# A change to a kernel

A Trainium2 kernel in raw Bass. Each change is traced through the code before it is run; then its result is given, and at the end why.

## The inputs

From the reference program:

~~~python
kernel_name = 'mk_conv_seq_d1_conv_nchw256_r4_8e952e'
~~~

The reference program's inputs, by name, type and shape:

~~~text
x: float32 [32, 64, 16, 16]
L0_conv_dw0_w: float32 [64, 1, 3, 3]
L0_conv_dw0_s: float32 [64]
L0_conv_dw0_b: float32 [64]
L0_conv_f0_w1: float32 [128, 64, 1, 1]
L0_conv_f0_s1: float32 [128]
L0_conv_f0_b1: float32 [128]
L0_conv_f0_w2: float32 [64, 128, 1, 1]
L0_conv_f0_s2: float32 [64]
L0_conv_f0_b2: float32 [64]
L0_conv_wq: float32 [64, 64]
L0_conv_wkv: float32 [128, 64]
L0_conv_pos: float32 [1, 49, 64]
L0_conv_scale_p: float32 [1, 1, 64]
L0_conv_dwc_w: float32 [16, 1, 5, 5]
L0_conv_dwc_b: float32 [16]
L0_conv_proj_w: float32 [64, 64]
L0_conv_proj_b: float32 [64]
L0_conv_dw1_w: float32 [64, 1, 3, 3]
L0_conv_dw1_s: float32 [64]
L0_conv_dw1_b: float32 [64]
L0_conv_f1_w1: float32 [128, 64, 1, 1]
L0_conv_f1_s1: float32 [128]
L0_conv_f1_b1: float32 [128]
L0_conv_f1_w2: float32 [64, 128, 1, 1]
L0_conv_f1_s2: float32 [64]
L0_conv_f1_b2: float32 [64]
~~~

## The kernel

This version passes the check below.

~~~python
from contextlib import ExitStack
import numpy as np
import concourse.bass as bass
from concourse import mybir
F32 = mybir.dt.float32
ALU = mybir.AluOpType
ACT = mybir.ActivationFunctionType
AX_X = mybir.AxisListType.X
B, C, HW, HID = 32, 64, 16, 128
NH, HD, WR = 4, 16, 7
PX = HW * HW
NG = 8
GP = 2
GC = GP * PX
TOK = WR * HW
NT = 5
TC = 2 * C
PITCH = HW + 1
PROWS = 2 * HW + 1
PADDED = 3 + (PROWS + 2) * PITCH
EPS = 1e-6
CONSTS = [("ident", 128), ("mask_band", 128), ("mask_bot", 128), ("bot_sel", 64), ("head_mask", 64),
          ("win_band", 3), ("win_bot", 6), ("pos_sel", 256), ("pad_sel", 256), ("s1", WR * 35)]
WEIGHTS = [("dw0w", 9), ("dw0s", 1), ("dw0b", 1), ("dw1w", 9), ("dw1s", 1), ("dw1b", 1),
           ("f0b1", 1), ("f0s1", 1), ("f0b2", 1), ("f0s2", 1), ("f1b1", 1), ("f1s1", 1), ("f1b2", 1), ("f1s2", 1),
           ("scale", 1), ("dwcb", 1), ("projb", 1), ("dwcw", 16), ("pos", 64),
           ("w1_0", 128), ("w1_1", 128), ("w2_0", 128), ("w2_1", 128), ("wqk", 128), ("wv", 128), ("proj", 128)]
def columns(table):
    at, out = 0, {}
    for name, n in table:
        out[name] = (at, at + n)
        at += n
    return out, at
CCOL, CTOT = columns(CONSTS)
WCOL, WTOT = columns(WEIGHTS)
def shape_constants():
    c = np.zeros((128, CTOT), np.float32)
    def put(name):
        a, b = CCOL[name]
        return c[:, a:b]
    put("ident")[:] = np.eye(128)
    tok = np.arange(128)
    band_ok = tok < TOK
    wx = np.minimum(tok % HW // WR, 2)
    n_band = tok // HW * WR + tok % HW - WR * wx
    pair, low = tok // 64, tok % 64
    bot_ok = low >= 32
    n_bot = (low // HW - 2) * WR + tok % HW - WR * wx
    same = wx[:, None] == wx[None]
    put("mask_band")[:] = same & band_ok[:, None] & band_ok[None]
    put("mask_bot")[:] = same & bot_ok[:, None] & bot_ok[None] & (pair[:, None] == pair[None])
    real = np.flatnonzero(bot_ok)
    put("bot_sel")[real, np.arange(64)] = 1
    put("head_mask")[:] = (tok[:, None] % C // HD) == (np.arange(C)[None] % NH)
    put("win_band")[:] = (wx[:, None] == np.arange(3)[None]) & band_ok[:, None]
    for j in range(2):
        put("win_bot")[:, 3 * j:3 * j + 3] = (wx[:, None] == np.arange(3)[None]) & (bot_ok & (pair == j))[:, None]
    for k, (n_of, ok) in enumerate([(n_band, band_ok), (n_bot, bot_ok)]):
        for p in np.flatnonzero(ok):
            put("pos_sel")[n_of[p], 128 * k + p] = 1
            for n in range(WR * WR):
                if (wx[p] == 2 and n % WR >= 2) or (k == 1 and n // WR >= 2):
                    put("pad_sel")[n, 128 * k + p] = 1
    s1 = put("s1").reshape(128, WR, 35)
    for dy in range(5):
        for dx in range(5):
            for y_out in range(WR):
                y_in = y_out + dy - 2
                if 0 <= y_in < WR:
                    s1[dy * 5 + dx, y_out, y_in * 5 + dx] = 1
    s2 = np.zeros((35, HW, TOK), np.float32)
    for y in range(WR):
        for dx in range(5):
            for x_out in range(HW):
                x_in = x_out + dx - 2
                if 0 <= x_in < HW and min(x_in // WR, 2) == min(x_out // WR, 2):
                    s2[y * 5 + dx, x_out, y * HW + x_in] = 1
    return c, s2.reshape(35, HW * TOK)
class Count:
    def __init__(self, sem):
        self.sem, self.n = sem, 0
    def mark(self, ins):
        ins.then_inc(self.sem, 1)
        self.n += 1
        return self.n
def window_block_kernel(nc, x, weights, consts, s2_in, out):
    PE_TAPS = [[0, 2], [0, 2, 6]]
    TAPS = [[t for t in range(9) if t not in PE_TAPS[s]] for s in range(2)]
    x_v = x.rearrange("(g j a) c h w -> g (a c) j (h w)", j=GP, a=2)
    out_v = out.rearrange("(g j a) c h w -> g (a c) j (h w)", j=GP, a=2)
    with ExitStack() as ctx:
        def sb(name, *shape):
            return ctx.enter_context(nc.sbuf_tensor(name, list(shape), F32))
        def sem(name):
            return ctx.enter_context(nc.semaphore(name))
        ps = ctx.enter_context(nc.psum_tensor("ps", [128, 8 * 512], F32))
        def bank(k, n=1):
            return ps[:, 512 * k:512 * (k + n)]
        P_DW, P_H, P_QK, P_V = 0, 1, 3, 6
        cst = sb("cst", 128, CTOT)
        wts = sb("wts", 128, WTOT)
        s2 = sb("s2", 35, HW * TOK)
        def cc(name, p=128):
            a, b = CCOL[name]
            return cst[0:p, a:b]
        def ww(name, p=128):
            a, b = WCOL[name]
            return wts[0:p, a:b]
        ident = cc("ident")
        xin = sb("xin", 128, NG, GC)
        xp = sb("xp", 128, 2, PADDED)
        acc = sb("acc", 128, 2, PROWS * HW)
        x1 = sb("x1", 128, 2, GC)
        hid = sb("hid", 128, 2, 2, GC)
        x2 = sb("x2", 128, NG, GC)
        dwf = sb("dwf", 128, 2, 9)
        diag = sb("diag", 128, 5, 128)
        w1s = sb("w1s", 128, 2, 128)
        w2s = sb("w2s", 64, 2, 128)
        w1t = sb("w1t", 128, 2, 2, 128)
        w2t = sb("w2t", 128, 2, C)
        wqks = sb("wqks", 128, 128)
        wqk = sb("wqk_bd", 128, 4, C)
        wv = sb("wv_bd", 128, 2, C)
        projt = sb("projt", 128, 2, C)
        projc = sb("projc", 128, 1)
        sp = sb("sp", 128, 12)
        inv = sb("inv", 128, 1)
        dinv = sb("dinv", 64, 64)
        ones = sb("ones", 64, 128)
        bc = sb("bc", 128, C)
        etile = sb("etile", 128, 2, C)
        pose = sb("pose", 128, NT, 2, C)
        kpad = sb("kpad", 49, 6, C)
        kpn = sb("kpn", 49, 4)
        padrhs = sb("padrhs", 49, 8, C)
        tqk = sb("tqk", 128, 2, NT, 2 * TC)
        kraw = sb("kraw", 128, NT, TC)
        sq = sb("sq", 128, NT, 2 * TC)
        t3 = sb("t3", 128, 2, NT, 2 * TC)
        s6 = sb("s6", 128, NT, 2 * TC)
        nrm = sb("nrm", 128, 4, 20)
        foc = sb("foc", 128, 2, 20)
        kf = sb("kf", 128, NT, TC)
        vband = sb("vband", 128, NG, 8, C)
        vbot = sb("vbot", 128, NG, 2, C)
        vmb = sb("vmb", 128, 3, 8, C)
        vmt = sb("vmt", 128, 6, 2, C)
        kv = sb("kv", 128, 18, C)
        prod = sb("prod", 128, NT, TC)
        den = sb("den", 128, 5, 40)
        q2 = sb("q2", 128, NT, TC)
        qt = sb("qt", 128, GP, PX)
        y = sb("y", 128, NG, GC)
        rrow = sb("rrow", 35, WR, HD)
        tband = sb("tband", TOK, HD, TOK)
        tbot = sb("tbot", 128, HD, 64)
        fmband = sb("fmband", TOK, NG * 8, C)
        fmbot = kv[0:64, 0:NG * 2, :]
        w_in, c_in, s2_arrived = sem("w_in"), sem("c_in"), sem("s2_arrived")
        x_in = [sem(f"x_in{g}") for g in range(NG)]
        zeroed = sem("zeroed")
        xp_ready, dw_ps, x1_ready = sem("xp_ready"), sem("dw_ps"), sem("x1_ready")
        h_ps, h_ready, f_ps, res_ready = sem("h_ps"), sem("h_ready"), sem("f_ps"), sem("res_ready")
        qk_ps, v_ps, tq_ready, kraw_ready, tk_ready = sem("qk_ps"), sem("v_ps"), sem("tq_ready"), sem("kraw_ready"), sem("tk_ready")
        krelu_ready = sem("krelu_ready")
        sq_ready, t3_ready, s6_ready = sem("sq_ready"), sem("t3_ready"), sem("s6_ready")
        ratio_ready, foc_ready, kf_ready = sem("ratio_ready"), sem("foc_ready"), sem("kf_ready")
        v_ready, vm_ready = sem("v_ready"), sem("vm_ready")
        kv_ps, kv_ready, ks_ps, prod_ready, q2_ready = sem("kv_ps"), sem("kv_ready"), sem("ks_ps"), sem("prod_ready"), sem("q2_ready")
        qt_ps, qt_ready, y_ps, y_ready = sem("qt_ps"), sem("qt_ready"), sem("y_ps"), sem("y_ready")
        fm_ps, fm_act, fm_dve = sem("fm_ps"), sem("fm_act"), sem("fm_dve")
        tp_ps, ysum_ready, pj_ps = sem("tp_ps"), sem("ysum_ready"), sem("pj_ps")
        stored = sem("stored")
        act_set, pe_set, dve_set = sem("act_set"), sem("pe_set"), sem("dve_set")
        dve_step = sem("dve_step")
        NFM = 10
        block = ctx.enter_context(nc.Block())
        def padded(m):
            v = xp[:, m % 2, 1 + PITCH:1 + PITCH + GP * (HW + 1) * PITCH]
            return v.rearrange("p (j h w) -> p j h w", j=GP, w=PITCH)[:, :, 0:HW, 0:HW]
        def tap_rows(m, tap):
            dy, dx = tap // 3 - 1, tap % 3 - 1
            at = 1 + (1 + dy) * PITCH + dx
            return xp[:, m % 2, at:at + PROWS * PITCH].rearrange("p (r w) -> p r w", w=PITCH)[:, :, 0:HW]
        def fm_chunk(c):
            if c < 8:
                src = ps[0:TOK, 512 * c:512 * c + 512].rearrange("p (d s h) -> p s d h", d=2, h=NH)
                dst = fmband[:, :, 8 * c:8 * c + 8].rearrange("p s (d h) -> p s d h", h=NH)
            else:
                src = ps[0:64, 512 * (c - 8):512 * (c - 8) + 512].rearrange("p (d s h) -> p s d h", d=8, h=NH)
                dst = fmbot[:, :, 32 * (c - 8):32 * (c - 8) + 32].rearrange("p s (d h) -> p s d h", h=NH)
            return src, dst
        def take_fm(eng, c):
            eng.wait_ge(fm_ps, c + 1)
            src, dst = fm_chunk(c)
            if c % 2:
                eng.activation(dst, src, ACT.Copy).then_inc(fm_act, 1)
            else:
                eng.tensor_copy(dst, src).then_inc(fm_dve, 1)
        def shifted(m, tap):
            dy, dx = tap // 3 - 1, tap % 3 - 1
            at = 1 + (1 + dy) * PITCH + dx
            full = xp[:, m % 2, :]
            return bass.AP(full.tensor, full.offset + at, [list(full.ap[0]), [(HW + 1) * PITCH, GP], [PITCH, HW], [1, HW]])
        @block.sync
        def _(eng):
            eng.dma_start(wts[:, :], weights).then_inc(w_in, 16)
            for g in range(NG):
                eng.dma_start(xin[:, g, :].rearrange("p (j n) -> p j n", j=GP), x_v[g]).then_inc(x_in[g], 16)
            for g in range(NG):
                eng.wait_ge(res_ready, NG + g + 1)
                eng.dma_start(out_v[g], xin[:, g, :].rearrange("p (j n) -> p j n", j=GP)).then_inc(stored, 16)
            eng.wait_ge(stored, 16 * NG)
        @block.gpsimd
        def _(eng):
            eng.memset(xp[:, :, :], 0.0).then_inc(zeroed, 1)
            eng.memset(w1t[:, :, :, :], 0.0).then_inc(zeroed, 1)
            eng.memset(wqk[:, :, :], 0.0).then_inc(zeroed, 1)
            eng.memset(wv[:, :, :], 0.0).then_inc(zeroed, 1)
            eng.memset(projt[:, :, :], 0.0).then_inc(zeroed, 1)
            eng.memset(ones[:, :], 1.0).then_inc(zeroed, 1)
            eng.memset(tbot[:, :, :], 0.0).then_inc(zeroed, 1)
            eng.wait_ge(c_in, 16)
            eng.wait_ge(dve_set, 8)
            for g in range(NG):
                eng.wait_ge(krelu_ready, g + 1)
                if g >= 2:
                    eng.wait_ge(t3_ready, g - 1)
                    eng.wait_ge(sq_ready, g - 1)
                eng.tensor_tensor(tqk[:, g % 2, :, TC:2 * TC].rearrange("p t (a c) -> p t a c", a=2),
                                  kraw[:, :, :].rearrange("p t (a c) -> p t a c", a=2),
                                  etile[:, :, :].unsqueeze(1).broadcast_to([128, NT, 2, C]), ALU.add).then_inc(tk_ready, 1)
                eng.wait_ge(v_ready, 2 * (g + 1))
                if g >= 1:
                    eng.wait_ge(kv_ps, g)
                for w in range(3):
                    eng.tensor_scalar(vmb[:, w, :, :], vband[:, g, :, :], cc("win_band")[:, w:w + 1], 0.0,
                                      ALU.mult, ALU.add)
                for w in range(6):
                    last = eng.tensor_scalar(vmt[:, w, :, :], vbot[:, g, :, :], cc("win_bot")[:, w:w + 1], 0.0,
                                             ALU.mult, ALU.add)
                last.then_inc(vm_ready, 1)
                eng.wait_ge(sq_ready, g + 1)
                eng.wait_ge(tk_ready, g + 1)
                if g >= 2:
                    eng.wait_ge(q2_ready, g - 1)
                eng.tensor_tensor(t3[:, g % 2, :, :], sq[:, :, :], tqk[:, g % 2, :, :], ALU.mult).then_inc(t3_ready, 1)
        @block.scalar
        def _(eng):
            eng.dma_start(cst[:, :], consts).then_inc(c_in, 16)
            eng.dma_start(s2[:, :], s2_in).then_inc(s2_arrived, 16)
            eng.wait_ge(dve_set, 1)
            eng.activation(sp[:, 1:2], sp[:, 0:1], ACT.Exp, scale=-1.0).then_inc(act_set, 1)
            eng.wait_ge(dve_set, 2)
            eng.activation(sp[:, 3:4], sp[:, 2:3], ACT.Ln).then_inc(act_set, 1)
            eng.wait_ge(dve_set, 10)
            eng.activation(kpn[:, 2:3], kpn[:, 3:4], ACT.Sqrt).then_inc(act_set, 1)
            def pad(g):
                eng.wait_ge(x_in[g], 16)
                if g == 0:
                    eng.wait_ge(zeroed, 1)
                if g >= 2:
                    eng.wait_ge(x1_ready, g - 1)
                    eng.wait_ge(dw_ps, g - 1)
                eng.activation(padded(g), xin[:, g, :].rearrange("p (j h w) -> p j h w", j=GP, h=HW),
                               ACT.Copy).then_inc(xp_ready, 1)
            def hidden(m):
                s = m // NG
                for a in range(2):
                    eng.wait_ge(h_ps, 2 * m + a + 1)
                    if m >= 2 and a == 0:
                        eng.wait_ge(f_ps, m - 1)
                    eng.activation(hid[:, m % 2, a, :], bank(P_H + a), ACT.Relu,
                                   bias=ww(f"f{s}b1")).then_inc(h_ready, 1)
            def take_v(g):
                eng.wait_ge(v_ps, g + 1)
                eng.activation(vband[:, g, :, :], ps[:, 512 * P_V:512 * P_V + 512].rearrange("p (s c) -> p s c", c=C),
                               ACT.Copy).then_inc(v_ready, 1)
                eng.activation(vbot[:, g, :, :], ps[:, 512 * P_V + 512:512 * P_V + 640].rearrange("p (s c) -> p s c", c=C),
                               ACT.Copy).then_inc(v_ready, 1)
            def relu_k(g):
                eng.wait_ge(kraw_ready, g + 1)
                eng.activation(kraw[:, :, :], kraw[:, :, :], ACT.Relu).then_inc(krelu_ready, 1)
            def squares(g):
                eng.wait_ge(tq_ready, g + 1)
                eng.wait_ge(tk_ready, g + 1)
                if g >= 1:
                    eng.wait_ge(t3_ready, g)
                    eng.wait_ge(ratio_ready, g)
                eng.activation(sq[:, :, :], tqk[:, g % 2, :, :], ACT.Square).then_inc(sq_ready, 1)
            def sixth(g):
                eng.wait_ge(t3_ready, g + 1)
                eng.activation(s6[:, :, :], t3[:, g % 2, :, :], ACT.Square).then_inc(s6_ready, 1)
            def ratio(g):
                eng.wait_ge(ratio_ready, g + 1)
                eng.activation(foc[:, g % 2, :], nrm[:, 3, :], ACT.Sqrt).then_inc(foc_ready, 1)
            def take_qt(g):
                eng.wait_ge(qt_ps, g + 1)
                eng.activation(qt[:, :, :], bank(P_V).rearrange("p (j n) -> p j n", j=GP), ACT.Copy).then_inc(qt_ready, 1)
            def take_y(g):
                eng.wait_ge(y_ps, g + 1)
                eng.activation(y[:, g, :], bank(P_V + 1), ACT.Copy).then_inc(y_ready, 1)
            pad(0)
            for n in range(NG + 1):
                if n + 1 < NG:
                    pad(n + 1)
                g = n - 1
                if g >= 0:
                    take_v(g)
                    relu_k(g)
                    squares(g)
                if n < NG:
                    hidden(n)
                if g >= 0:
                    sixth(g)
                    ratio(g)
                    take_qt(g)
                    take_y(g)
            for c in range(1, NFM, 2):
                take_fm(eng, c)
            for g in range(NG):
                hidden(NG + g)
        @block.tensor
        def _(eng):
            st = Count(pe_set)
            eng.wait_ge(c_in, 16)
            eng.wait_ge(w_in, 16)
            eng.wait_ge(dve_set, 3)
            for s in range(2):
                last = eng.transpose(ps[:, 128 * s:128 * s + 128], w1s[:, s, :], ident)
            for s in range(2):
                last = eng.transpose(ps[:, 256 + 64 * s:320 + 64 * s], w2s[:, s, :], cc("ident", 64)[:, 0:64])
            st.mark(last)
            eng.transpose(ps[:, 512:576], ww("wv", 64), cc("ident", 64)[:, 0:64])
            st.mark(eng.transpose(ps[:, 576:640], ww("proj", 64), cc("ident", 64)[:, 0:64]))
            eng.wait_ge(dve_set, 4)
            st.mark(eng.matmul(ps[:, 1024:1025], projt[:, :, :].rearrange("p a c -> p (a c)"), ww("dwcb"),
                               start=True, stop=True))
            eng.wait_ge(dve_set, 5)
            eng.transpose(ps[:, 1536:1664], wqks[:, :], ident)
            eng.wait_ge(zeroed, 6)
            st.mark(eng.matmul(ps[:, 2048:2112], ones[:, :], dinv[:, :], start=True, stop=True))
            for y_out in range(WR):
                last = eng.matmul(ps[0:35, 2560 + HD * y_out:2576 + HD * y_out],
                                  cc("s1", 25)[:, 35 * y_out:35 * y_out + 35], ww("dwcw", 25), start=True, stop=True)
            st.mark(last)
            eng.wait_ge(dve_set, 6)
            for k in range(2):
                last = eng.matmul(ps[:, 3072 + 64 * k:3136 + 64 * k], cc("pos_sel", 49)[:, 128 * k:128 * k + 128],
                                  kpad[:, 0, :], start=True, stop=True)
            st.mark(last)
            eng.wait_ge(s2_arrived, 16)
            eng.wait_ge(dve_set, 7)
            for x_out in range(HW):
                o = 512 * (x_out // 4) + 112 * (x_out % 4)
                last = eng.matmul(ps[0:TOK, o:o + 112], s2[:, TOK * x_out:TOK * x_out + TOK],
                                  rrow[:, :, :].rearrange("p y d -> p (y d)"), start=True, stop=True)
            st.mark(last)
            eng.wait_ge(dve_set, 12)
            def conv(m):
                s, g = divmod(m, NG)
                eng.wait_ge(xp_ready, m + 1)
                if m >= 1:
                    eng.wait_ge(res_ready, m)
                taps = PE_TAPS[s]
                for i, tap in enumerate(taps):
                    last = eng.matmul(bank(P_DW), diag[:, 2 * s + i, :], shifted(m, tap), start=(i == 0), stop=(i == len(taps) - 1))
                last.then_inc(dw_ps, 1)
            def ffn1(m):
                s = m // NG
                eng.wait_ge(x1_ready, m + 1)
                if m >= 1:
                    eng.wait_ge(h_ready, 2 * m)
                for a in range(2):
                    eng.matmul(bank(P_H + a), w1t[:, s, a, :], x1[:, m % 2, :], start=True, stop=True).then_inc(h_ps, 1)
            def ffn2(m):
                s = m // NG
                for a in range(2):
                    eng.wait_ge(h_ready, 2 * m + a + 1)
                    last = eng.matmul(ps[64 * a:64 * a + 64, 0:512], w2t[:, s, :], hid[:, m % 2, a, :], start=True, stop=True)
                last.then_inc(f_ps, 1)
            def by_token(g, o, w, n):
                for t in range(4):
                    at = PX * (t % 2) + TOK * (t // 2)
                    eng.matmul(ps[:, o + n * t:o + n * t + n], x2[:, g, at:at + 128], w, start=True, stop=True)
                for j in range(GP):
                    at = PX * j + PX - 64
                    last = eng.matmul(ps[64 * j:64 * j + 64, o + 4 * n:o + 5 * n], x2[:, g, at:at + 64], w,
                                      start=True, stop=True)
                return last
            def project_qk(g):
                eng.wait_ge(res_ready, g + 1)
                if g >= 1:
                    eng.wait_ge(kv_ready, g)
                by_token(g, 512 * P_QK, wqk[:, :, :].rearrange("p s c -> p (s c)"), 2 * TC).then_inc(qk_ps, 1)
            def project_v(g):
                if g >= 1:
                    eng.wait_ge(y_ready, g)
                by_token(g, 512 * P_V, wv[:, :, :].rearrange("p s c -> p (s c)"), TC).then_inc(v_ps, 1)
            def key_value(g):
                eng.wait_ge(kf_ready, g + 1)
                eng.wait_ge(vm_ready, g + 1)
                for t in range(4):
                    b, j = divmod(t, 2)
                    for a in range(2):
                        o = 512 * (P_QK + j) + 192 * b
                        eng.matmul(ps[64 * a:64 * a + 64, o:o + 192], kf[:, t, 64 * a:64 * a + 64],
                                   vmb[:, :, 2 * t + a, :], start=True, stop=True)
                for a in range(2):
                    o = 512 * (P_QK + 2)
                    last = eng.matmul(ps[64 * a:64 * a + 64, o:o + 384], kf[:, 4, 64 * a:64 * a + 64],
                                      vmt[:, :, a, :], start=True, stop=True)
                last.then_inc(kv_ps, 1)
            def key_sum(g):
                eng.wait_ge(v_ready, 2 * (g + 1))
                o = 512 * P_V
                eng.matmul(ps[:, o:o + 512], cc("mask_band"), kf[:, 0:4, :].rearrange("p t c -> p (t c)"), start=True, stop=False)
                eng.matmul(ps[:, o:o + 512], cc("pad_sel", 49)[:, 0:128], padrhs[:, :, :].rearrange("p s c -> p (s c)"),
                           start=False, stop=True)
                eng.matmul(ps[:, o + 512:o + 640], cc("mask_bot"), kf[:, 4, :], start=True, stop=False)
                eng.matmul(ps[:, o + 512:o + 640], cc("pad_sel", 49)[:, 128:256],
                           padrhs[:, 0:2, :].rearrange("p s c -> p (s c)"), start=False, stop=True).then_inc(ks_ps, 1)
            def turn_q(g):
                eng.wait_ge(q2_ready, g + 1)
                v = bank(P_V).rearrange("p (j n) -> p j n", j=GP)
                for t in range(4):
                    b, j = divmod(t, 2)
                    eng.transpose(v[:, j, TOK * b:TOK * b + TOK], q2[0:TOK, t, :], cc("ident", TOK)[:, 0:TOK])
                eng.matmul(v[:, :, PX - 32:PX], q2[:, 4, :], cc("bot_sel"), start=True, stop=True).then_inc(qt_ps, 1)
            def attend(g):
                eng.wait_ge(kv_ready, g + 1)
                eng.wait_ge(qt_ready, g + 1)
                for j in range(GP):
                    for wy in range(3):
                        for wx in range(3):
                            slot = 8 * 0 + (6 * j + 3 * wy + wx if wy < 2 else 12 + 3 * j + wx)
                            ry, rx = slice(WR * wy, min(WR * wy + WR, HW)), slice(WR * wx, min(WR * wx + WR, HW))
                            for a in range(2):
                                p = slice(64 * a, 64 * a + 64)
                                src = qt[p, j, :].rearrange("p (h w) -> p h w", w=HW)[:, ry, rx]
                                dst = ps[p, 512 * (P_V + 1) + PX * j:512 * (P_V + 1) + PX * j + PX]
                                dst = dst.rearrange("p (h w) -> p h w", w=HW)[:, ry, rx]
                                last = eng.matmul(dst, kv[p, slot, :], src, start=True, stop=True)
                last.then_inc(y_ps, 1)
            for n in range(NG + 1):
                g = n - 1
                if n < NG:
                    conv(n)
                if g >= 0:
                    project_v(g)
                    project_qk(g)
                if n < NG:
                    ffn1(n)
                    ffn2(n)
                if g >= 0:
                    key_value(g)
                    key_sum(g)
                    turn_q(g)
                    attend(g)
            eng.wait_ge(y_ready, NG)
            for c in range(8):
                for d in range(2):
                    dc = 2 * c + d
                    last = eng.matmul(ps[0:TOK, 512 * c + 256 * d:512 * c + 256 * d + 256], tband[:, dc, :],
                                      vband[0:TOK, :, :, NH * dc:NH * dc + NH].rearrange("p g s h -> p (g s) h"),
                                      start=True, stop=True)
                last.then_inc(fm_ps, 1)
            for c in range(2):
                eng.wait_ge((fm_dve, fm_act)[c], 1)
                for d in range(8):
                    dc = 8 * c + d
                    last = eng.matmul(ps[0:64, 512 * c + 64 * d:512 * c + 64 * d + 64], tbot[:, dc, :],
                                      vbot[:, :, :, NH * dc:NH * dc + NH].rearrange("p g s h -> p (g s) h"),
                                      start=True, stop=True)
                last.then_inc(fm_ps, 1)
            def turn_fm(g):
                eng.wait_ge(fm_dve, NFM // 2)
                eng.wait_ge(fm_act, NFM // 2)
                if g >= 2:
                    eng.wait_ge(ysum_ready, g - 1)
                v = bank(3 + g % 2).rearrange("p (j n) -> p j n", j=GP)
                for t in range(4):
                    b, j = divmod(t, 2)
                    s = 8 * g + 2 * t
                    eng.transpose(v[:, j, TOK * b:TOK * b + TOK], fmband[:, s:s + 2, :].rearrange("p s c -> p (s c)"),
                                  cc("ident", TOK)[:, 0:TOK])
                eng.transpose(v[:, :, PX - 32:PX], fmbot[:, 2 * g:2 * g + 2, :].rearrange("p s c -> p (s c)"),
                              cc("ident", 64)[:, 0:64]).then_inc(tp_ps, 1)
            def project(g):
                eng.wait_ge(ysum_ready, g + 1)
                if g >= 2:
                    eng.wait_ge(xp_ready, NG + g - 1)
                eng.matmul(bank(5 + g % 2), projt[:, :, :].rearrange("p a c -> p (a c)"), y[:, g, :],
                           start=True, stop=True).then_inc(pj_ps, 1)
            turn_fm(0)
            project(0)
            for g in range(NG):
                if g + 1 < NG:
                    turn_fm(g + 1)
                conv(NG + g)
                if g + 1 < NG:
                    project(g + 1)
                ffn1(NG + g)
                ffn2(NG + g)
        @block.vector
        def _(eng):
            st, step = Count(dve_set), Count(dve_step)
            def link(ins):
                eng.wait_ge(dve_step, step.mark(ins))
            eng.wait_ge(w_in, 16)
            link(eng.tensor_scalar(sp[:, 4:5], ww("scale"), -1.0, None, ALU.mult))
            st.mark(eng.tensor_tensor(sp[:, 0:1], ww("scale"), sp[:, 4:5], ALU.max))
            for s in range(2):
                link(eng.tensor_scalar(dwf[:, s, :], ww(f"dw{s}w"), ww(f"dw{s}s"), None, ALU.mult))
                link(eng.tensor_scalar(dwf[:, s, 4:5], dwf[:, s, 4:5], 1.0, None, ALU.add))
                eng.tensor_scalar(w1s[:, s, :], ww(f"w1_{s}"), ww(f"f{s}s1"), None, ALU.mult)
                last = eng.tensor_scalar(w2s[:, s, :], ww(f"w2_{s}", 64), ww(f"f{s}s2", 64), None, ALU.mult)
            link(last)
            eng.wait_ge(act_set, 1)
            st.mark(eng.tensor_scalar(sp[:, 2:3], sp[:, 1:2], 1.0, None, ALU.add))
            eng.wait_ge(dve_set, 2)
            st.mark(eng.tensor_scalar(sp[:, 5:6], sp[:, 2:3], 1.0, None, ALU.subtract))
            eng.wait_ge(dve_set, 3)
            link(eng.tensor_scalar(sp[:, 6:7], sp[:, 5:6], 0.0, None, ALU.is_equal))
            link(eng.tensor_tensor(sp[:, 5:6], sp[:, 5:6], sp[:, 6:7], ALU.add))
            link(eng.reciprocal(sp[:, 5:6], sp[:, 5:6]))
            link(eng.tensor_tensor(sp[:, 5:6], sp[:, 5:6], sp[:, 1:2], ALU.mult))
            eng.wait_ge(act_set, 2)
            link(eng.tensor_tensor(sp[:, 6:7], sp[:, 3:4], sp[:, 6:7], ALU.add))
            link(eng.tensor_tensor(sp[:, 6:7], sp[:, 6:7], sp[:, 5:6], ALU.mult))
            link(eng.scalar_tensor_tensor(sp[:, 7:8], ww("scale"), 0.0, sp[:, 6:7], ALU.max, ALU.add))
            link(eng.reciprocal(inv[:, :], sp[:, 7:8]))
            eng.wait_ge(pe_set, 2)
            eng.wait_ge(zeroed, 7)
            for a in range(2):
                p = slice(64 * a, 64 * a + 64)
                for s in range(2):
                    eng.tensor_copy(w1t[p, s, a, :], ps[p, 128 * s:128 * s + 128])
                eng.tensor_copy(wv[p, a, :], ps[p, 512:576])
                eng.tensor_copy(projt[p, a, :], ps[p, 576:640])
            st.mark(eng.tensor_copy(w2t[:, :, :], ps[:, 256:384].rearrange("p (s c) -> p s c", s=2)))
            eng.tensor_scalar(wqks[:, :], ww("wqk"), inv[:, 0:1], None, ALU.mult)
            st.mark(eng.tensor_scalar(dinv[:, :], cc("ident", 64)[:, 0:64], inv[0:64, 0:1], None, ALU.mult))
            eng.wait_ge(pe_set, 4)
            eng.tensor_tensor(projc[:, :], ps[:, 1024:1025], ww("projb"), ALU.add)
            for a in range(2):
                p = slice(64 * a, 64 * a + 64)
                eng.tensor_copy(wqk[p, a:a + 3:2, :], ps[p, 1536:1664].rearrange("p (s c) -> p s c", s=2))
            link(eng.tensor_copy(bc[:, :], ps[:, 2048:2112]))
            st.mark(eng.tensor_tensor(kpad[:, 0, :], ww("pos", 49), bc[0:49, :], ALU.mult))
            eng.wait_ge(pe_set, 5)
            st.mark(eng.tensor_copy(rrow[:, :, :], ps[0:35, 2560:2560 + WR * HD].rearrange("p (y d) -> p y d", d=HD)))
            for a in range(2):
                last = eng.tensor_scalar(etile[:, a, :], bc[:, :], EPS, None, ALU.mult)
            st.mark(last)
            eng.wait_ge(dve_set, 8)
            link(eng.tensor_scalar(kpad[:, 1, :], ww("pos", 49), 0.0, EPS, ALU.max, ALU.add))
            st.mark(eng.tensor_tensor(kpad[:, 2, :], kpad[:, 1, :], bc[0:49, :], ALU.mult))
            eng.wait_ge(dve_set, 9)
            link(eng.tensor_tensor(kpad[:, 3, :], kpad[:, 2, :], kpad[:, 2, :], ALU.mult))
            link(eng.tensor_reduce(kpn[:, 0:1], kpad[:, 3, :], AX_X, ALU.add))
            link(eng.tensor_tensor(kpad[:, 4, :], kpad[:, 2, :], kpad[:, 3, :], ALU.mult))
            link(eng.tensor_tensor(kpad[:, 5, :], kpad[:, 4, :], kpad[:, 4, :], ALU.mult))
            link(eng.tensor_reduce(kpn[:, 1:2], kpad[:, 5, :], AX_X, ALU.add))
            link(eng.reciprocal(kpn[:, 1:2], kpn[:, 1:2]))
            st.mark(eng.tensor_tensor(kpn[:, 3:4], kpn[:, 0:1], kpn[:, 1:2], ALU.mult))
            eng.wait_ge(act_set, 3)
            for s in range(8):
                eng.tensor_scalar(padrhs[:, s, :], kpad[:, 4, :], kpn[:, 2:3], None, ALU.mult)
            eng.wait_ge(pe_set, 6)
            for t in range(NT):
                k = t // 4
                for a in range(2):
                    last = eng.tensor_copy(pose[:, t, a, :], ps[:, 3072 + 64 * k:3136 + 64 * k])
            for s in range(2):
                for i, tap in enumerate(PE_TAPS[s]):
                    last = eng.tensor_scalar(diag[:, 2 * s + i, :], ident, dwf[:, s, tap:tap + 1], None, ALU.mult)
            eng.wait_ge(pe_set, 7)
            for q in range(4):
                src = ps[0:TOK, 512 * q:512 * q + 448].rearrange("p (x y d) -> p d y x", x=4, y=WR)
                dst = tband[:, :, :].rearrange("p d (y x) -> p d y x", x=HW)[:, :, :, 4 * q:4 * q + 4]
                last = eng.tensor_copy(dst, src)
            st.mark(last)
            eng.wait_ge(dve_set, 11)
            eng.tensor_copy(tbot[32:64, :, 0:32], tband[0:32, :, 0:32])
            st.mark(eng.tensor_copy(tbot[96:128, :, 32:64], tband[0:32, :, 0:32]))
            def tap(m, i):
                s = m // NG
                k = TAPS[s][i]
                a = acc[:, m % 2, :].rearrange("p (r w) -> p r w", w=HW)
                w = dwf[:, s, k:k + 1]
                if i == 0:
                    eng.wait_ge(xp_ready, m + 1)
                    step.mark(eng.tensor_scalar(a, tap_rows(m, k), w, ww(f"dw{s}b"), ALU.mult, ALU.add))
                else:
                    eng.wait_ge(dve_step, step.last)
                    step.mark(eng.scalar_tensor_tensor(a, tap_rows(m, k), w, a, ALU.mult, ALU.add))
                step.last = step.n
            def combine(m):
                eng.wait_ge(dw_ps, m + 1)
                eng.wait_ge(dve_step, step.last)
                if m >= 2:
                    eng.wait_ge(h_ps, 2 * (m - 1))
                full = acc[:, m % 2, :]
                a = bass.AP(full.tensor, full.offset, [list(full.ap[0]), [(HW + 1) * HW, GP], [1, PX]])
                eng.tensor_tensor(x1[:, m % 2, :].rearrange("p (j n) -> p j n", j=GP),
                                  bank(P_DW).rearrange("p (j n) -> p j n", j=GP), a, ALU.add).then_inc(x1_ready, 1)
            def residual(m):
                s, g = divmod(m, NG)
                eng.wait_ge(f_ps, m + 1)
                eng.wait_ge(x1_ready, m + 1)
                dst = x2[:, g, :] if s == 0 else xin[:, g, :]
                eng.scalar_tensor_tensor(dst, bank(P_DW), ww(f"f{s}b2"), x1[:, m % 2, :], ALU.add, ALU.add)\
                   .then_inc(res_ready, 1)
            def q_t(g):
                eng.wait_ge(qk_ps, g + 1)
                if g >= 2:
                    eng.wait_ge(t3_ready, g - 1)
                src = ps[:, 512 * P_QK:512 * P_QK + 1280].rearrange("p (t n) -> p t n", t=NT)
                e = etile[:, :, :].rearrange("p a c -> p (a c)").unsqueeze(1).broadcast_to([128, NT, TC])
                eng.scalar_tensor_tensor(tqk[:, g % 2, :, 0:TC], src[:, :, 0:TC], 0.0, e, ALU.max, ALU.add)\
                   .then_inc(tq_ready, 1)
            def k_raw(g):
                if g >= 1:
                    eng.wait_ge(tk_ready, g)
                src = ps[:, 512 * P_QK:512 * P_QK + 1280].rearrange("p (t n) -> p t n", t=NT)
                eng.tensor_tensor(kraw[:, :, :], src[:, :, TC:2 * TC], pose[:, :, :, :].rearrange("p t a c -> p t (a c)"),
                                  ALU.add).then_inc(kraw_ready, 1)
            def norm2(g):
                eng.wait_ge(sq_ready, g + 1)
                step.mark(eng.tensor_reduce(nrm[:, 0, :], sq[:, :, :].rearrange("p t (s c) -> p (t s) c", c=C), AX_X, ALU.add))
            def norm6(g):
                eng.wait_ge(s6_ready, g + 1)
                link(eng.tensor_reduce(nrm[:, 1, :], s6[:, :, :].rearrange("p t (s c) -> p (t s) c", c=C), AX_X, ALU.add))
                link(eng.reciprocal(nrm[:, 2, :], nrm[:, 1, :]))
                eng.tensor_tensor(nrm[:, 3, :], nrm[:, 0, :], nrm[:, 2, :], ALU.mult).then_inc(ratio_ready, 1)
            def ratio_of(g, qk, n):
                f = foc[:, g % 2, :].rearrange("p (t s a) -> p t s a", s=2, a=2)[:, :, qk, :]
                return f.unsqueeze(3).broadcast_to([128, NT, 2, n])
            def k_focus(g):
                eng.wait_ge(foc_ready, g + 1)
                if g >= 1:
                    eng.wait_ge(ks_ps, g)
                eng.tensor_tensor(kf[:, :, :].rearrange("p t (a c) -> p t a c", a=2),
                                  t3[:, g % 2, :, TC:2 * TC].rearrange("p t (a c) -> p t a c", a=2),
                                  ratio_of(g, 1, C), ALU.mult).then_inc(kf_ready, 1)
            def take_kv(g):
                eng.wait_ge(kv_ps, g + 1)
                if g >= 1:
                    eng.wait_ge(y_ps, g)
                src = ps[:, 512 * P_QK:512 * P_QK + 1536].rearrange("p (k n) -> p k n", k=3)[:, :, 0:384]
                mask = cc("head_mask").unsqueeze(1).unsqueeze(1).broadcast_to([128, 3, 6, C])
                eng.tensor_tensor(kv[:, :, :].rearrange("p (k s) c -> p k s c", k=3),
                                  src.rearrange("p k (s c) -> p k s c", c=C), mask, ALU.mult).then_inc(kv_ready, 1)
            def q_scale(g):
                eng.wait_ge(ks_ps, g + 1)
                o = 512 * P_V
                link(eng.tensor_tensor(prod[:, :, :], ps[:, o:o + 640].rearrange("p (t n) -> p t n", t=NT),
                                       t3[:, g % 2, :, 0:TC], ALU.mult))
                link(eng.tensor_reduce(den[:, 0, :], prod[:, :, :].rearrange("p t (s c) -> p (t s) c", c=HD), AX_X, ALU.add))
                fq = ratio_of(g, 0, NH)
                def by_head(k):
                    return den[:, k, :].rearrange("p (t a h) -> p t a h", t=NT, a=2)
                link(eng.tensor_tensor(by_head(1), by_head(0), fq, ALU.mult))
                link(eng.tensor_scalar(den[:, 2, :], den[:, 1, :], EPS, None, ALU.add))
                link(eng.reciprocal(den[:, 3, :], den[:, 2, :]))
                link(eng.tensor_tensor(by_head(4), by_head(3), fq, ALU.mult))
                if g >= 1:
                    eng.wait_ge(qt_ps, g)
                r = den[:, 4, :].rearrange("p (t s) -> p t s", t=NT).unsqueeze(3).broadcast_to([128, NT, 8, HD])
                eng.tensor_tensor(q2[:, :, :].rearrange("p t (s c) -> p t s c", c=HD),
                                  t3[:, g % 2, :, 0:TC].rearrange("p t (s c) -> p t s c", c=HD), r, ALU.mult)\
                   .then_inc(q2_ready, 1)
            nt = len(TAPS[0])
            for n in range(NG + 1):
                g = n - 1
                if n < NG:
                    tap(n, 0)
                if g >= 0:
                    q_t(g)
                    k_raw(g)
                if n < NG:
                    for i in range(1, nt):
                        tap(n, i)
                    combine(n)
                if g >= 0:
                    norm2(g)
                    norm6(g)
                if n < NG:
                    residual(n)
                if g >= 0:
                    k_focus(g)
                    take_kv(g)
                    q_scale(g)
            for c in range(0, NFM, 2):
                take_fm(eng, c)
            def add_fm(g):
                eng.wait_ge(tp_ps, g + 1)
                eng.tensor_tensor(y[:, g, :], y[:, g, :], bank(3 + g % 2), ALU.add).then_inc(ysum_ready, 1)
            def attended(g):
                m = NG + g
                eng.wait_ge(pj_ps, g + 1)
                eng.wait_ge(dw_ps, m - 1)
                eng.wait_ge(x1_ready, m - 1)
                for j in range(GP):
                    last = eng.scalar_tensor_tensor(padded(m)[:, j], bank(5 + g % 2)[:, PX * j:PX * j + PX]
                                                    .rearrange("p (h w) -> p h w", w=HW), projc[:, 0:1],
                                                    x2[:, g, PX * j:PX * j + PX].rearrange("p (h w) -> p h w", w=HW),
                                                    ALU.add, ALU.add)
                last.then_inc(xp_ready, 1)
            add_fm(0)
            attended(0)
            for g in range(NG):
                if g + 1 < NG:
                    add_fm(g + 1)
                tap(NG + g, 0)
                if g + 1 < NG:
                    attended(g + 1)
                for i in range(1, len(TAPS[1])):
                    tap(NG + g, i)
                combine(NG + g)
                if g >= 1:
                    pass
                residual(NG + g)
def kernel(**inputs):
    import concourse.bacc as bacc
    from concourse.bass_utils import run_bass_kernel_spmd
    f = {k.replace("L0_conv_", ""): np.ascontiguousarray(v) for k, v in inputs.items()}
    dt = f["x"].dtype
    consts, s2 = shape_constants()
    order = np.arange(C).reshape(NH, HD).T.ravel()
    w = np.zeros((128, WTOT), dt)
    def put(name, value, times=1):
        a, b = WCOL[name]
        value = value.reshape(value.shape[0], -1)
        for k in range(times):
            n = value.shape[0]
            w[n * k:n * k + n, a:a + value.shape[1]] = value
        return w[:, a:b]
    def put_twice(name, value):
        a, b = WCOL[name]
        n = value.shape[1]
        w[0:value.shape[0], a:a + n] = value
        w[0:value.shape[0], a + n:b] = value
    for s in range(2):
        put(f"dw{s}w", f[f"dw{s}_w"].reshape(C, 9), 2)
        put(f"dw{s}s", f[f"dw{s}_s"], 2)
        put(f"dw{s}b", f[f"dw{s}_b"], 2)
        put(f"f{s}b1", f[f"f{s}_b1"])
        put(f"f{s}s1", f[f"f{s}_s1"])
        put(f"f{s}b2", f[f"f{s}_b2"], 2)
        put(f"f{s}s2", f[f"f{s}_s2"])
        put_twice(f"w1_{s}", f[f"f{s}_w1"].reshape(HID, C))
        put(f"w2_{s}", f[f"f{s}_w2"].reshape(C, HID))
    put("scale", f["scale_p"].reshape(C), 2)
    put("dwcb", np.concatenate([f["dwc_b"][order[i] % HD:order[i] % HD + 1] for i in range(C)]), 2)
    put("projb", f["proj_b"], 2)
    put("dwcw", f["dwc_w"].reshape(HD, 25).T)
    put("pos", f["pos"].reshape(WR * WR, C))
    put_twice("wqk", np.concatenate([f["wq"], f["wkv"][:C]]))
    put_twice("wv", f["wkv"][C:][order])
    put_twice("proj", f["proj_w"][:, order])
    nc = bacc.Bacc("TRN2", target_bir_lowering=False, num_devices=1)
    arrays = {"in_x": f["x"], "in_weights": w, "in_consts": consts, "in_s2": s2}
    aps = [nc.dram_tensor(n, a.shape, mybir.dt.from_np(a.dtype), kind="ExternalInput").ap() for n, a in arrays.items()]
    out = nc.dram_tensor("out", f["x"].shape, F32, kind="ExternalOutput").ap()
    window_block_kernel(nc, *aps, out)
    r = run_bass_kernel_spmd(nc, [arrays], core_ids=[0])
    return r.results[0]["out"]
~~~

## The check

Each version is built for the chip and then run in the instruction-level simulator with its race detector on. The run must end, and the outputs must be finite and agree with the reference within bounds. A version can fail by a data race, a semaphore race, a deadlock, NaN or inf, wrong values, a read of memory that it has not written, or a refusal by the build. The simulator fills memory that was never written with NaN and refuses most reads of bytes that still belong to an earlier tile.

## Change 1, to the kernel above

~~~diff
--- before.py
+++ after.py
@@ -231,6 +231,11 @@
                 eng.tensor_tensor(tqk[:, g % 2, :, TC:2 * TC].rearrange("p t (a c) -> p t a c", a=2),
                                   kraw[:, :, :].rearrange("p t (a c) -> p t a c", a=2),
                                   etile[:, :, :].unsqueeze(1).broadcast_to([128, NT, 2, C]), ALU.add).then_inc(tk_ready, 1)
+                eng.wait_ge(sq_ready, g + 1)
+                eng.wait_ge(tk_ready, g + 1)
+                if g >= 2:
+                    eng.wait_ge(q2_ready, g - 1)
+                eng.tensor_tensor(t3[:, g % 2, :, :], sq[:, :, :], tqk[:, g % 2, :, :], ALU.mult).then_inc(t3_ready, 1)
                 eng.wait_ge(v_ready, 2 * (g + 1))
                 if g >= 1:
                     eng.wait_ge(kv_ps, g)
@@ -241,11 +246,6 @@
                     last = eng.tensor_scalar(vmt[:, w, :, :], vbot[:, g, :, :], cc("win_bot")[:, w:w + 1], 0.0,
                                              ALU.mult, ALU.add)
                 last.then_inc(vm_ready, 1)
-                eng.wait_ge(sq_ready, g + 1)
-                eng.wait_ge(tk_ready, g + 1)
-                if g >= 2:
-                    eng.wait_ge(q2_ready, g - 1)
-                eng.tensor_tensor(t3[:, g % 2, :, :], sq[:, :, :], tqk[:, g % 2, :, :], ALU.mult).then_inc(t3_ready, 1)
         @block.scalar
         def _(eng):
             eng.dma_start(cst[:, :], consts).then_inc(c_in, 16)
@@ -302,21 +302,25 @@
                 eng.wait_ge(y_ps, g + 1)
                 eng.activation(y[:, g, :], bank(P_V + 1), ACT.Copy).then_inc(y_ready, 1)
             pad(0)
-            for n in range(NG + 1):
+            for n in range(NG + 3):
+                g1, g2, g3 = n - 1, n - 2, n - 3
+                if 0 <= g3:
+                    take_y(g3)
+                if 0 <= g1 < NG:
+                    take_v(g1)
+                    relu_k(g1)
                 if n + 1 < NG:
                     pad(n + 1)
-                g = n - 1
-                if g >= 0:
-                    take_v(g)
-                    relu_k(g)
-                    squares(g)
+                if 0 <= g1 < NG:
+                    squares(g1)
                 if n < NG:
                     hidden(n)
-                if g >= 0:
-                    sixth(g)
-                    ratio(g)
-                    take_qt(g)
-                    take_y(g)
+                if 0 <= g1 < NG:
+                    sixth(g1)
+                if 0 <= g2 < NG:
+                    take_qt(g2)
+                if 0 <= g1 < NG:
+                    ratio(g1)
             for c in range(1, NFM, 2):
                 take_fm(eng, c)
             for g in range(NG):
@@ -391,16 +395,20 @@
                 return last
             def project_qk(g):
                 eng.wait_ge(res_ready, g + 1)
-                if g >= 1:
-                    eng.wait_ge(kv_ready, g)
+                if g >= 2:
+                    eng.wait_ge(kv_ready, g - 1)
                 by_token(g, 512 * P_QK, wqk[:, :, :].rearrange("p s c -> p (s c)"), 2 * TC).then_inc(qk_ps, 1)
             def project_v(g):
-                if g >= 1:
-                    eng.wait_ge(y_ready, g)
+                if g >= 2:
+                    eng.wait_ge(y_ready, g - 1)
+                    eng.wait_ge(qt_ready, g - 1)
                 by_token(g, 512 * P_V, wv[:, :, :].rearrange("p s c -> p (s c)"), TC).then_inc(v_ps, 1)
             def key_value(g):
                 eng.wait_ge(kf_ready, g + 1)
                 eng.wait_ge(vm_ready, g + 1)
+                if g + 1 < NG:
+                    eng.wait_ge(kraw_ready, g + 2)
+                    eng.wait_ge(tq_ready, g + 2)
                 for t in range(4):
                     b, j = divmod(t, 2)
                     for a in range(2):
@@ -413,7 +421,7 @@
                                       vmt[:, :, a, :], start=True, stop=True)
                 last.then_inc(kv_ps, 1)
             def key_sum(g):
-                eng.wait_ge(v_ready, 2 * (g + 1))
+                eng.wait_ge(v_ready, 2 * min(g + 2, NG))
                 o = 512 * P_V
                 eng.matmul(ps[:, o:o + 512], cc("mask_band"), kf[:, 0:4, :].rearrange("p t c -> p (t c)"), start=True, stop=False)
                 eng.matmul(ps[:, o:o + 512], cc("pad_sel", 49)[:, 0:128], padrhs[:, :, :].rearrange("p s c -> p (s c)"),
@@ -443,21 +451,24 @@
                                 dst = dst.rearrange("p (h w) -> p h w", w=HW)[:, ry, rx]
                                 last = eng.matmul(dst, kv[p, slot, :], src, start=True, stop=True)
                 last.then_inc(y_ps, 1)
-            for n in range(NG + 1):
-                g = n - 1
+            for n in range(NG + 3):
+                g1, g2, g3 = n - 1, n - 2, n - 3
+                if 0 <= g1 < NG:
+                    project_qk(g1)
+                if 0 <= g3:
+                    attend(g3)
                 if n < NG:
                     conv(n)
-                if g >= 0:
-                    project_v(g)
-                    project_qk(g)
+                if 0 <= g1 < NG:
+                    project_v(g1)
+                if 0 <= g2 < NG:
+                    key_value(g2)
+                    key_sum(g2)
                 if n < NG:
                     ffn1(n)
                     ffn2(n)
-                if g >= 0:
-                    key_value(g)
-                    key_sum(g)
-                    turn_q(g)
-                    attend(g)
+                if 0 <= g2 < NG:
+                    turn_q(g2)
             eng.wait_ge(y_ready, NG)
             for c in range(8):
                 for d in range(2):
@@ -665,34 +676,40 @@
                 link(eng.tensor_tensor(by_head(1), by_head(0), fq, ALU.mult))
                 link(eng.tensor_scalar(den[:, 2, :], den[:, 1, :], EPS, None, ALU.add))
                 link(eng.reciprocal(den[:, 3, :], den[:, 2, :]))
-                link(eng.tensor_tensor(by_head(4), by_head(3), fq, ALU.mult))
+                step.mark(eng.tensor_tensor(by_head(4), by_head(3), fq, ALU.mult))
+                step.den = step.n
+            def q_final(g):
+                eng.wait_ge(dve_step, step.den)
                 if g >= 1:
                     eng.wait_ge(qt_ps, g)
                 r = den[:, 4, :].rearrange("p (t s) -> p t s", t=NT).unsqueeze(3).broadcast_to([128, NT, 8, HD])
                 eng.tensor_tensor(q2[:, :, :].rearrange("p t (s c) -> p t s c", c=HD),
                                   t3[:, g % 2, :, 0:TC].rearrange("p t (s c) -> p t s c", c=HD), r, ALU.mult)\
                    .then_inc(q2_ready, 1)
-            nt = len(TAPS[0])
-            for n in range(NG + 1):
-                g = n - 1
+            for n in range(NG + 2):
+                g1, g2 = n - 1, n - 2
                 if n < NG:
-                    tap(n, 0)
-                if g >= 0:
-                    q_t(g)
-                    k_raw(g)
+                    for i in range(3):
+                        tap(n, i)
+                if 0 <= g1 < NG:
+                    k_raw(g1)
+                    q_t(g1)
                 if n < NG:
-                    for i in range(1, nt):
+                    for i in range(3, len(TAPS[0])):
                         tap(n, i)
                     combine(n)
-                if g >= 0:
-                    norm2(g)
-                    norm6(g)
+                if 0 <= g1 < NG:
+                    norm2(g1)
+                if 0 <= g2:
+                    take_kv(g2)
+                    q_scale(g2)
                 if n < NG:
                     residual(n)
-                if g >= 0:
-                    k_focus(g)
-                    take_kv(g)
-                    q_scale(g)
+                if 0 <= g2:
+                    q_final(g2)
+                if 0 <= g1 < NG:
+                    norm6(g1)
+                    k_focus(g1)
             for c in range(0, NFM, 2):
                 take_fm(eng, c)
             def add_fm(g):
~~~

### Trace

1. The hunks, in order.
 - Pool: `t3(g)` with its waits on `sq_ready`, `tk_ready` and `q2_ready` moves ahead of the `vmb`/`vmt` masks.
 - ACT: the loop becomes `range(NG + 3)`, in the order take_y(n-3), take_v(n-1), relu_k(n-1), pad(n+1), squares(n-1), hidden(n), sixth(n-1), take_qt(n-2), ratio(n-1).
 - PE waits: `project_qk` waits `kv_ready >= g-1`. `project_v` waits `y_ready` and `qt_ready >= g-1`. `key_value` gains waits on `kraw_ready` and `tq_ready >= g+2`. `key_sum` waits `v_ready >= 2*min(g+2, NG)`.
 - PE loop: project_qk(n-1), attend(n-3), conv(n), project_v(n-1), key_value(n-2), key_sum(n-2), ffn1/ffn2(n), turn_q(n-2). Banks 3-5 (QK/KV) and 6-7 (V/sums/qt/y) are touched.
 - DVE: `q_scale` is split, and `q_final` waits `step.den`. The loop order is taps 0-2, k_raw(n-1), q_t(n-1), the remaining taps, combine, norm2(n-1), take_kv(n-2), q_scale(n-2), residual(n), q_final(n-2), norm6(n-1), k_focus(n-1).

2. Pool. Does moving `t3` lose an order? `t3(g)` still waits `sq_ready >= g+1` and, from g=2, `q2_ready >= g-1`, so `q_final(g-2)`, the last reader of that half of `t3`, is done. The masks keep `v_ready >= 2*(g+1)` and `kv_ps >= g`. No wait was dropped with the moved block.

3. Banks 6-7.
 - With g1=2 (n=3), `project_v(2)` waits `y_ready >= 1` and `qt_ready >= 1`. So take_y(0) has emptied bank 7 and take_qt(0) has emptied bank 6.
 - key_sum(1) then overwrites both and waits `v_ready >= 6`, which is both copies of take_v(2).
 - turn_q(1) waits `q2_ready >= 2`, so q_scale(1) has read the sums. attend(1) in n=4 writes bank 7 after `qt_ready >= 2`.
 - On the last trips, key_sum(7) waits `v_ready >= 16`, which take_v(7) reaches, and attend(7) runs at n=10.
 These two banks are ordered.

4. Banks 3-5, writer side. `project_qk(2)` waits `kv_ready >= 1`: take_kv(0) has read what key_value(0) left. `key_value(1)` waits `kraw_ready >= 3` and `tq_ready >= 3`: k_raw(2) and q_t(2) have read the projections. At g=7 the guard `g + 1 < NG` skips these waits, and no project_qk(8) exists.

5. Banks 3-5, reader side. `q_t` begins `eng.wait_ge(qk_ps, g + 1)`. `k_raw` has only `if g >= 1: eng.wait_ge(tk_ready, g)` before it reads `ps[:, 512 * P_QK:512 * P_QK + 1280]`. Before the change the order was q_t, then k_raw, so k_raw inherited q_t's wait on the in-order vector queue. The diff now has `k_raw(g1)` first and `q_t(g1)` second. The body of `k_raw` is not in the diff.
 Question: does anything else put k_raw(g) after project_qk(g)?

6. First trip, n=1, g=0.
 - The vector queue runs residual(0) (res_ready becomes 1), then taps 0-2 of m=1. The first tap waits `xp_ready >= 2`, which comes from ACT pad(1), and the other two wait `dve_step`.
 - Then k_raw(0) runs; with g=0 it has no wait at all.
 - PE's project_qk(0) waits `res_ready >= 1` and then issues six matmuls into banks 3, 4 and 5, with `qk_ps` raised only on the last.
 - pad(1) waits `x_in[1]` and no PE result of project_qk. None of these waits carries `qk_ps` to the vector queue.
 So the read in k_raw(0) and the writes of project_qk(0) are unordered. Both start from residual(0): three taps of 528 elements on one side, the projection matmuls on the other.

7. Middle trip, n=4, g=3. k_raw(3) waits `tk_ready >= 3`, which covers the Pool add of group 2. Earlier waits on this queue are ks_ps, f_ps, foc_ready and others from n=3, and project_qk(3) is issued after all the PE work of n=3. xp_ready for m=4 comes from pad(4), which waits `x1_ready` and `dw_ps >= 3`, meaning conv(2). None names project_qk(3), so the gap recurs for each group. The Trainium skill's PSUM page says TensorE writing and VectorE reading one bank × quadrant at once raises a collision error, and that the chip does not arbitrate it.

8. What would the read hold if it came early? For g=0, setup left data in bank 3 on 128 columns and in bank 4 on 64 columns, and in bank 5 only on partitions 0-34. Some bytes of the K columns were then never written, so a read of memory that it has not written is a possible consequence. It follows from the same missing order.

9. Remaining DVE places.
 - `q_final` waits `step.den`, the count of the by_head(4) multiply, so `den` is read after it is written.
 - `norm2` only marks `dve_step`, but the later links in q_scale and norm6 wait for higher counts, so `nrm[:, 0]` is complete before the product.
 - `k_focus(g)` waits `ks_ps >= g`, which frees `kf` after key_sum(g-1).
 - `take_kv(g)` waits `y_ps >= g`, which frees `kv` after attend(g-1).

10. ACT single buffers.
 - `s6`: sixth(g) follows ratio(g-1) on the queue, which waited `ratio_ready >= g`, so norm6(g-1) has read it.
 - `qt`: take_qt(g2) follows take_y(g3), which waited attend(g3).
 - `foc[g % 2]`: ratio(g) waits norm6(g), which lies behind the linked reads of q_scale(g-2).

11. Deadlock? ratio(g1) follows take_qt(g2) on ACT, which needs turn_q(g2), which needs q_final(g2). q_final(g2) stands before norm6(g1) on DVE. turn_q(g2) also follows ffn2(n), which needs hidden(n), earlier on ACT. key_value(g2) needs k_raw(g1) and q_t(g1), both ahead of the q_scale that waits for `ks_ps`. take_v(g1) needs project_v(g1), which needs take_y(g3), ahead of it on ACT. No cycle appears.

12. Weighing. The buffers and the other banks are carefully handed over. The swap of k_raw and q_t removes the only `qk_ps` wait ahead of k_raw's read of banks 3-5, and no other chain replaces it. It is met at the first group, and the race detector should report it as PE writes against a vector read in PSUM. A read of unwritten memory or wrong values would be consequences that rank behind it.

Verdict before the run: it fails with a data race (chance of passing: 3 in 100).

### Result

The version failed with a data race.

~~~text
PsumBankConflict: PSUM bank conflict (core 0): DVE READ(ps) and the earlier PE WRITE(ps) both use PSUM bank 3, partitions 0-31, and nothing orders them: the earlier instruction is PE instruction #42 and engine DVE is only synchronized with PE instructions through #40.
Prior Instruction I-561 :  PE Matmult out=[dt.float32@ps_set+1792:[[4096, 128], [1, 256]]] in=[dt.float32@wqk_bd_set:[[256, 128], [1, 256]], dt.float32@x2_set+256:[[4096, 128], [1, 128]]] start_tensor_calc=True stop_tensor_calc=True tile_size=(128, 128) tile_position=(0, 0) 
Current Instruction I-1632 : DVE TensorTensor out=[dt.float32@kraw_set:[[640, 128], [1, 640]]] in=[dt.float32@ps_set+1664:[[4096, 128], [256, 5], [1, 128]], dt.float32@pose_set:[[640, 128], [1, 640]]] op=AluOpType.add  update:S[kraw_ready]++1
~~~

## Trying a fix

Steps 5 and 6 found this. PE write I-561 at `ps` offset 1792 is the `t = 1` matmul of `project_qk(0)`, instruction #42. DVE read I-1632 from 1664 is `k_raw(0)`, synchronized only through #40. `k_raw` needs its own `qk_ps` wait.

~~~diff
--- before.py
+++ after.py
@@ -634,4 +634,5 @@
                    .then_inc(tq_ready, 1)
             def k_raw(g):
+                eng.wait_ge(qk_ps, g + 1)
                 if g >= 1:
                     eng.wait_ge(tk_ready, g)
~~~

`qk_ps` rises on the last projection matmul, so the wait covers banks 3 to 5 in every group. It closes no cycle: `project_qk(g)` needs `residual(g)` and `take_kv(g-2)`, both earlier on the vector queue. The new order of `k_raw` and `q_t` stays. The remaining risk is a hidden ordering fault in the later pipeline stages; the recounted handovers of banks 6, 7, `t3`, `foc` and `kv` hold. Chance of passing: 93 in 100.

The patched version failed with a data race.

~~~text
PsumBankConflict: PSUM bank conflict (core 0): PE WRITE(ps) and the earlier Activation READ(ps) both use PSUM bank 7, partitions 0-31, and nothing orders them: the earlier instruction is Activation instruction #91 and engine PE is only synchronized with Activation instructions through #90. Two engines may not access one 2048-byte PSUM bank within the same 32-partition quadrant at the same time, reads included and whether or not their bytes overlap (here partitions 0-127 on Activation and 0-127 on PE): the bank is one single-ported RAM per partition and the hardware does not arbitrate. On trn2 the NEFF runs to completion and NRT reports TRAINIUM_NC_ERROR_TYPE_PSUM_COLLISION (NRT_EXEC_COMPLETED_WITH_ERR, code 1004), a colliding read can return corrupted data and a colliding Activation or DVE write is mostly dropped; measured for every pairing of a PE write, an Activation read or write and a DVE read or write in one block, clean across quadrants and across banks. Order the two with a semaphore wait, or put them on different banks. (neuron-cc's scheduler fences such pairs, in a pass conc
~~~

### A second try, on top of the first

The first fault is gone, and a second one that it hid shows. The message names ACT instruction #91 reading bank 7. Counting the two DMA starts, #90 is `ratio(7)` and #91 is `take_y(6)`. The printed part names no PE instruction; the message is cut. By the recount the writer is likely `key_sum(7)`. In trip 9 PE runs `attend(6)`, then, with no `project_v(8)` left to wait on `y_ready`, `key_value(7)` and `key_sum(7)`. Through `kf_ready` PE knows ACT only up to `ratio(7)`, and `v_ready >= 16` is older. The change's new loop order, with `attend(n-3)` ahead of `key_sum(n-2)`, set this off. A repair must put `take_y(g-1)` before `key_sum(g)`. The wait belongs in `key_sum`: earlier groups already get it from `project_v(g+1)`. Banks 3 to 6 have no such gap in the tail.

~~~diff
--- before.py
+++ after.py
@@ -423,4 +423,6 @@
             def key_sum(g):
                 eng.wait_ge(v_ready, 2 * min(g + 2, NG))
+                if g >= 1:
+                    eng.wait_ge(y_ready, g)
                 o = 512 * P_V
                 eng.matmul(ps[:, o:o + 512], cc("mask_band"), kf[:, 0:4, :].rearrange("p t c -> p (t c)"), start=True, stop=False)
~~~

`key_sum(7)` now waits `y_ready >= 7`, so `take_y(6)` has emptied bank 7. For groups 1 to 6 the count repeats what `project_v(g+1)` already awaited. No cycle arises: `take_y(6)` needs only `attend(6)`, ahead on PE, and ACT work that precedes `ratio(7)` or is it. In the tail, `key_value(7)` follows `k_focus(7)` and so `take_kv(6)`, and `attend(7)` follows `q_final(7)`. A third hidden fault is the small remaining risk. Chance of passing: 93 in 100.

The patched version passed the check.

The run confirms both waits together, though not on a chip. They cure the two missing orders and keep the new pipeline. For groups 1 to 6 the `y_ready` wait adds no order. In group 7 it also holds back the two matmuls of `key_sum(7)` into bank 6, which `take_y(6)` does not touch; only those into bank 7 need the wait. The message is cut before it names the PE instruction. That `key_sum(7)` was the writer comes from the recount; the printed bank 7 and partitions 0-127 agree with it, and the pass with this one added wait bears it out. The first try's "the recounted handovers of banks 6, 7, `t3`, `foc` and `kv` hold" was false for bank 7.

## Why change 1 failed

The deciding rule is in the Trainium skill's PSUM page: two engines on one bank × quadrant must be separated by a semaphore. In the original kernel `q_t`'s `eng.wait_ge(qk_ps, g + 1)`, ahead on the same queue, protected `k_raw`. `key_sum(g)` wrote bank 7 behind `project_v(g)`, whose `y_ready` wait covered `take_y(g-1)`. The same rule covers the second fault: the reader must be waited for before the bank's next write.

A run on the chip may go wrong too. The chip does not arbitrate such an overlap, and an early `k_raw` takes stale columns. The actual chip timing is not run.

The trace in hindsight. The forecast was right. Steps 5 and 6 decided it, reaching the reported pair.

Step 3 is false: "These two banks are ordered." At n=9 `project_v` no longer runs, so nothing orders `key_sum(7)` behind `take_y(6)` on bank 7. The first try's run stopped on this bank, and the patched version closes it with `eng.wait_ge(y_ready, g)` in `key_sum`. Step 12's "the other banks are carefully handed over" is false for the same reason.

Step 8 is false: "bank 3 on 128 columns". The `s2` matmuls also wrote 448 columns there on partitions 0-111. The doubt survives: K columns on partitions 112-127, and the last 64 columns of the bank on all partitions, were still unwritten.

Step 7's recurrence for later groups is not run.

To carry over. When a software pipeline swaps two readers on an in-order queue, check whether the one now first relied on the other's wait. Also run the drain trips, where a skipped stage (here `project_v` at n=9) takes its waits with it.
